# A change to a kernel

A Trainium2 kernel in raw Bass. Each change is traced through the code before it is run; then its result is given, and at the end why.

## The inputs

From the reference program:

~~~python
kernel_name = 'mk_decoder_preln_d1_seqx_r4_af5c03'
~~~

The reference program's inputs, by name, type and shape:

~~~text
x: float32 [8, 256, 512]
ctx_2048: float32 [8, 256, 512]
L0_attn_Wq: float32 [512, 512]
L0_attn_Wkv: float32 [512, 512]
L0_attn_Wo: float32 [512, 512]
L0_attn_bo: float32 [512]
L0_xattn_ssm_kernel: float32 [32, 512]
L0_xattn_D: float32 [32]
L0_ffn_gate_w: float32 [64, 512]
L0_ffn_e_bias: float32 [64]
L0_ffn_w1: float32 [64, 256, 512]
L0_ffn_w2: float32 [64, 512, 256]
L0_ffn_shared_up_w: float32 [1024, 512]
L0_ffn_shared_down_w: float32 [512, 1024]
~~~

## The kernel

This version passes the check below. Parts that the changes do not touch are left out, as marked.

~~~python
import numpy as np
from contextlib import ExitStack
import concourse.bass as bass
from concourse import mybir
P = 128
B, S, D = 8, 256, 512
T = B * S
NT = T // P
DC = D // P
H, KVH, HD = 16, 8, 32
NEG = -1e9
WIN, GLOB = 128, 64
PAIRS = B // 2
QB = 3
SH, SD = 32, 8
NPAIR = 36
E, K, NG, TKG, CAP, I = 64, 6, 8, 4, 128, 256
SHD = 1024
ROWS = T + P
XW = D + E
EPS = 1e-5
TILES3 = list(range(1, NT, 2)) + list(range(0, NT, 2))
NBANK = 8
class Fills:
    def __init__(self, before, names, times=1):
        self.before, self.at, per = list(before), {}, [0] * NBANK
        for name, bank in names:
            assert name not in self.at, name
            self.at[name] = (bank, per[bank])
            per[bank] += 1
        self.per = per
        self.after = [a + times * b for a, b in zip(before, per)]
    def bank(self, name):
        return self.at[name][0]
    def free(self, name, i=0):
        bank, n = self.at[name]
        return (self.before[bank] + n + 1) + i * self.per[bank]
    def drained(self, name, i=0):
        return self.free(name, i) + 1
    def all_drained(self, bank):
        return self.after[bank] + 1
    def filled(self, name, i=0):
        bank, n = self.at[name]
        return (self.before[bank] + n + 1) + i * self.per[bank]
def program(nc, a, out):
    f32, u32 = mybir.dt.float32, mybir.dt.uint32
    ALU, ACT, AX = mybir.AluOpType, mybir.ActivationFunctionType, mybir.AxisListType
    V, G, A, TE = nc.vector, nc.gpsimd, nc.scalar, nc.tensor
    ds = bass.ds
    toep = nc.dram_tensor("toeplitz_rows", (SH, P + D), f32, kind="Internal").ap()
    xrows = nc.dram_tensor("token_rows", (ROWS, XW), f32, kind="Internal").ap()
    ctx = ExitStack()
    with ctx:
        def sb(name, shape, dt=f32):
            return ctx.enter_context(nc.sbuf_tensor(name, shape, dt))
        def sem(name):
            return ctx.enter_context(nc.semaphore(name))
        X = sb("residual", [P, NT, D])
        QT2 = sb("features_T", [P, DC, T])
        x3T = QT2
        ident = sb("ident", [P, P])
# ... lines 62 to 76 left out
        AREA = 34400
        arena = sb("arena", [P, AREA])
        place = [0]
        def carve(shape, at=None, rows=P):
            n = int(np.prod(shape))
            if at is not None:
                place[0] = at
            v = arena[0:rows, place[0]:place[0] + n]
            place[0] += n
            assert place[0] <= AREA, place[0]
            if len(shape) > 1:
                names = "abcde"[:len(shape)]
                v = v.rearrange(f"p ({' '.join(names)}) -> p {' '.join(names)}",
                                **{c: s for c, s in zip(names, shape)})
            return v
        wq = carve([DC, D], at=0)
        wkv = carve([DC, D])
        wo = carve([DC, D])
# ... lines 95 to 106 left out
        vkey = carve([2, QB, D // 2])
        prob = carve([2, KVH, QB, P])
        pT = carve([KVH, QB, P])
        negmax = carve([2, KVH, QB])
        rowsum = carve([2, KVH, QB])
        rinv = carve([2, KVH, QB])
        inv_s = carve([64])
        asum = carve([4])
        edec = carve([4])
        cgate = carve([3])
        spare = QT2[:].rearrange("p c t -> p (c t)")
        kbd = spare[:, 0:3072].rearrange("p (b c g t) -> p b c g t", b=2, c=2, g=4)
        tq = spare[:, 3072:3072 + 3 * D].rearrange("p (m d) -> p m d", m=3)
        tk = spare[:, 3072 + 3 * D:3072 + 9 * D // 2].rearrange("p (m d) -> p m d", m=3)
        osb = spare[:, 5376:6912].rearrange("p (b q d) -> p b q d", b=2, q=QB)
        oT = carve([2, 4, S])
        NTR = 4
        tring = carve([NTR, D], at=0)
        cring = carve([NTR, DC * B, 12])
        O2 = carve([DC, B, S])
        kvb = carve([NTR, DC * B, NPAIR], at=11904)
# ... lines 128 to 132 left out
        NW = 4
# ... lines 134 to 139 left out
        NX = 4
        x3 = carve([NX, D], at=0)
        W = carve([NT, E], at=9216)
# ... lines 143 to 161 left out
        UE = 8
# ... lines 163 to 169 left out
        ps = ctx.enter_context(nc.psum_tensor("ps", [P, NBANK, 512], f32))
        full = [sem(f"bank{k}_filled") for k in range(NBANK)]
        empt = [sem(f"bank{k}_drained") for k in range(NBANK)]
# ... lines 173 to 184 left out
        asum_ready = sem("asum_ready")
        edec_ready = sem("edec_ready")
        cgate_ready = sem("cgate_ready")
        tq_ready = sem("rope_cos_part_ready")
        rope_ready = sem("rope_ready")
        max_ready = sem("row_max_ready")
        prob_ready = sem("prob_ready")
        stats2_ready = sem("ln2_stats_ready")
        rstd2_ready = sem("ln2_rstd_ready")
        xl2_ready = sem("xl2_ready")
        head_loaded = [sem(f"head_slot{k}_loaded") for k in range(NTR)]
        kv_ready = sem("kv_products_ready")
        qx_ready = sem("q_cyclic_ready")
# ... lines 198 to 226 left out
        turn = [0]
        def rot(*fills):
            for f in fills:
                names.append((f, turn[0] % NBANK))
                turn[0] += 1
        def scores(b, c):
            rot(*[("s", b, c, q) for q in range(QB)])
        def prepared_fills(part):
            rot(*{"xT": [("xT", u) for u in range(4)],
                  "qk": [(f, m) for m in range(3) for f in "qk"],
                  "kqT": [(f, m) for m in range(3) for f in ("kT", "qT")]}[part])
        def pair_fills(more):
# ... lines 239 to 243 left out
            if more:
                prepared_fills("xT")
            rot(*[("pT", 0, 1, q) for q in range(QB)])
            scores(1, 1)
            if more:
                prepared_fills("qk")
            rot(*[("pv", 0, q) for q in range(QB)])
            rot(*[("pT", 1, 0, q) for q in range(QB)])
            rot(*[("pT", 1, 1, q) for q in range(QB)])
            rot(("mean", 0), *[("oT", 0, c) for c in range(2)])
            if more:
                prepared_fills("kqT")
            rot(*[("pv", 1, q) for q in range(QB)])
            rot(("mean", 1), ("wo", 0, 0), *[("oT", 1, c) for c in range(2)])
            rot(("wo", 0, 1), ("wo", 1, 0), ("wo", 1, 1))
        for part in ("xT", "qk", "kqT"):
            prepared_fills(part)
        FA0 = Fills([0] * NBANK, names)
        names = []
        pair_fills(True)
        FA = Fills(FA0.after, names, PAIRS - 1)
        names = []
        pair_fills(False)
        FA1 = Fills(FA.after, names)
        FQ = Fills(FA1.after, [(("x2T", t), 4 + t % 4) for t in range(NT)])
# ... lines 269 to 272 left out
        FC = Fills(FQ.after, names)
# ... lines 274 to 277 left out
        FS = Fills(FC.after, names)
        FE = Fills(FS.after, [(("xgT", s), s % 2) for s in range(UE)] + [(("h", s), 2 + s % 2) for s in range(UE)]
# ... lines 280 to 283 left out
        def _(sp):
# ... lines 285 to 300 left out
            sp.dma_start(toep[:], kpad[:]).then_inc(toep_written, 16)
            sp.wait_ge(full[FA1.bank(("vlo",))], FA1.filled(("vlo",)))
            sp.wait_ge(toep_written, 16)
            toep_v = bass.AP(toep.tensor, 1, [[P + D, SH], [1, P], [1, D]])
# ... lines 305 to 325 left out
        def _(pool):
# ... lines 327 to 333 left out
            G.drain()
            G.affine_select(out=ident[:], in_=ident[:], compare_op=ALU.not_equal, fill=1.0, base=0,
                            pattern=[[-1, P]], channel_multiplier=1).then_inc(consts_ready, 1)
            def ln1_rstd(i):
                pool.wait_ge(stats_ready, i + 1)
                G.tensor_tensor(rstd1[:], rstd1[:], minus_half[:, 0:4], ALU.pow).then_inc(rstd_ready, 1)
            def prepare(F, n, i):
                pool.wait_ge(xln_ready, i * 4 + 4)
                G.tensor_tensor(X[:, ds(i * 4, 4), :], X[:, ds(i * 4, 4), :],
                                bo.unsqueeze(1).broadcast_to((P, 4, D)), ALU.add).then_inc(bo_added, 1)
                for m in range(3):
                    cos = rope[:, min(m, 1), 0, :]
                    for f in "kq":
                        pool.wait_ge(empt[F.bank((f, m))], F.drained((f, m), n))
                    G.tensor_tensor(tk[:, m, :].rearrange("p (h d) -> p h d", d=HD),
                                    ks[:, m, :].rearrange("p (h d) -> p h d", d=HD),
                                    cos.unsqueeze(1).broadcast_to((P, KVH, HD)), ALU.mult)
                    G.tensor_tensor(tq[:, m, :].rearrange("p (h d) -> p h d", d=HD),
                                    qs[:, m, :].rearrange("p (h d) -> p h d", d=HD),
                                    cos.unsqueeze(1).broadcast_to((P, H, HD)), ALU.mult).then_inc(tq_ready, 1)
            ln1_rstd(0)
            pool.wait_ge(tables_loaded, 16 * 4)
            prepare(FA0, 0, 0)
            pool.wait_ge(small_loaded, 32)
            G.tensor_tensor(kpad[:, P:P + 1], kpad[:, P:P + 1], dcol[:], ALU.add).then_inc(pad_ready, 1)
            with pool.Fori(0, PAIRS - 1) as i:
                ln1_rstd(i + 1)
                prepare(FA, i, i + 1)
            def pair_products(s, i):
                pool.wait_ge(head_loaded[s], i * 32 + 32)
                pool.wait_ge(conv_filled[s], i + 1)
                c = cring[:, s, :, :]
                G.tensor_tensor(kvb[:, s, :, 0:32].rearrange("p m (d i) -> p m d i", d=4),
                                c[:, :, 0:SD].unsqueeze(2).broadcast_to((P, DC * B, 4, SD)),
                                bass.AP(c.tensor, c.offset, [list(c.ap[0]), [12, DC * B], [1, 4], [1, SD]]),
                                ALU.mult)
                G.tensor_tensor(kvb[:, s, :, 32:36], c[:, :, 0:4], c[:, :, 4:8], ALU.mult).then_inc(kv_ready, 1)
            def half_sums(s, i):
                pool.wait_ge(conv_used[s], i + 2)
                pv = prodb[:, s % 2, 2 * B:, :, :].rearrange("p m j k -> p (m j) k")
                G.tensor_tensor(halfsum[:, s % 2].rearrange("p m j k -> p (m j) k"), pv[:, :, 0:4], pv[:, :, 4:8],
                                ALU.add).then_inc(half_ready, 1)
# ... lines 376 to 409 left out
            def gather(s):
                pool.indirect_dma_start(xg[:, s, :], None, xrows, bass.IndirectOffsetOnAxis(ap=idxg[:, s:s + 1], axis=0))\
                    .then_inc(xg_loaded[s], 16)
            def scatter(s, i, before):
                pool.wait_ge(y_ready[s % 2], i * (UE // 2) + (s // 2 + 2))
                if before is not None:
                    pool.wait_ge(added, before)
                    pool.sem_inc(scatter_landed, 1)
                pool.indirect_dma_start(out, bass.IndirectOffsetOnAxis(ap=idxs[:, s % 2:s % 2 + 1], axis=0),
                                        ysb[:, s % 2, :], None, compute_op=ALU.add).then_inc(added, 16)
            def scatter_tile(i):
                pool.wait_ge(tile_ready, i + 2)
                pool.wait_ge(added, i * (16 * (UE + 1)) + 16 * UE)
                pool.sem_inc(scatter_landed, 1)
                pool.indirect_dma_start(out, bass.IndirectOffsetOnAxis(ap=idxt[:, 0:1], axis=0),
                                        ytile, None, compute_op=ALU.add).then_inc(added, 16)
# ... lines 426 to 440 left out
        def _(act):
            def load(dst, name, s):
                act.dma_start(dst, a[name]).then_inc(s, 16)
            load(wq, "wq", w_loaded)
            load(wkv, "wkv", w_loaded)
# ... lines 446 to 450 left out
            load(dcol[:], "skip", small_loaded)
            def evacuate(fills, name, i, dst, src, scale=None):
                bank = fills.bank(name)
                act.wait_ge(full[bank], fills.filled(name, i))
                kw = {} if scale is None else {"scale": scale}
                A.activation(dst, src, ACT.Copy, **kw).then_inc(empt[bank], 1)
            def quad(bank, rows=P):
                return ps[0:rows, bank, :].rearrange("p (c t) -> p c t", c=4)
            def exps(b, c, i):
                for q in range(QB):
                    act.wait_ge(max_ready, i * 12 + ((2 * b + c) * QB + q + 1))
                    for k in range(4 * c, 4 * c + 4):
                        ins = A.activation(prob[:, b, k, q, :], prob[:, b, k, q, :], ACT.Exp,
                                           bias=negmax[:, b, k, q:q + 1], scale=1.0,
                                           accum_out=rowsum[:, b, k, q:q + 1])
                    ins.then_inc(prob_ready, 1)
            def probs_T(F, n, b, c):
                for q in (0, 2):
                    name = ("pT", b, c, q)
                    evacuate(F, name, n, pT[:, 4 * c:4 * c + 4, q, :], quad(F.bank(name)))
            def attended_T(F, n, b):
                for c in range(2):
                    name = ("oT", b, c)
                    evacuate(F, name, n,
                             oT[:, b, 2 * c:2 * c + 2, 64:S].rearrange("p r (q t) -> p q r t", q=QB),
                             ps[:, F.bank(name), 0:3 * P].rearrange("p (q r t) -> p q r t", q=QB, r=2))
            def gate_exps(i):
                act.wait_ge(asum_ready, i + 1)
                A.activation(edec, asum, ACT.Exp, scale=-1.0).then_inc(edec_ready, 1)
            def tokens_T(F, n):
                for u in range(4):
                    name = ("xT", u)
                    src = quad(F.bank(name))
                    if u == 2:
                        act.wait_ge(full[F.bank(name)], F.filled(name, n))
                        A.activation(xlnT[:, :, 1, 64:P], src[:, :, 0:64], ACT.Copy)
                        A.activation(xlnT[:, :, 1, 0:64], src[:, :, 64:P], ACT.Copy).then_inc(empt[F.bank(name)], 1)
                    else:
                        evacuate(F, name, n, xlnT[:, :, {0: 0, 1: 2, 3: 3}[u], :], src)
            def lower_v(F, n):
                bank = F.bank(("vlo",))
                act.wait_ge(full[bank], F.filled(("vlo",), n))
                A.activation(vlo, ps[:, bank, :].rearrange("p (b d) -> p b d", b=2), ACT.Copy)
                for b in range(2):
                    rows = slice(64, P) if b == 0 else slice(0, 64)
                    for q in (1, 2):
                        ins = A.activation(vkey[0:64, b, q, :], ps[rows, bank, b * 256:(b + 1) * 256], ACT.Copy)
                ins.then_inc(empt[bank], 1)
            def qk(F, n, i):
                act.wait_ge(cgate_ready, i + 1)
                for m in range(3):
                    evacuate(F, ("q", m), n, qs[:, m, :], ps[:, F.bank(("q", m)), :], scale=cgate[:, m:m + 1])
                    evacuate(F, ("k", m), n, ks[:, m, :], ps[:, F.bank(("k", m)), 0:D // 2])
            def qk_T(F, n):
                bank = F.bank(("kT", 0))
                act.wait_ge(full[bank], F.filled(("kT", 0), n))
                for g in range(4):
                    rows = slice(32 * g, 32 * g + 32)
                    ins = A.activation(kbd[rows, :, :, g, 0:64],
                                       ps[rows, bank, 0:2 * P].rearrange("p (c b t) -> p b c t", c=2, b=2), ACT.Copy)
                ins.then_inc(empt[bank], 1)
                for m in range(3):
                    evacuate(F, ("qT", m), n, qT[:, m, :, :, :].rearrange("p n k t -> p k n t"),
                             quad(F.bank(("qT", m))).rearrange("p k (n t) -> p k n t", n=2))
            def attention(F, n, i, more):
                exps(0, 0, i)
                exps(0, 1, i)
                lower_v(F, n)
                probs_T(F, n, 0, 0)
                if more:
                    tokens_T(F, n)
                probs_T(F, n, 0, 1)
                exps(1, 0, i)
                if more:
                    gate_exps(i + 1)
                exps(1, 1, i)
                if more:
                    qk(F, n, i + 1)
                probs_T(F, n, 1, 0)
                probs_T(F, n, 1, 1)
                attended_T(F, n, 0)
                if more:
                    qk_T(F, n)
                attended_T(F, n, 1)
            tokens_T(FA0, 0)
            gate_exps(0)
            qk(FA0, 0, 0)
            qk_T(FA0, 0)
            with act.Fori(0, PAIRS - 1) as i:
                attention(FA, i, i, True)
# ... lines 541 to 551 left out
            with act.Fori(0, SH // NTR) as i:
                for s in range(NTR):
                    h = i * NTR + s
                    act.wait_ge(conv_used[s], i + 1)
                    A.activation(qx[:, s, :, 0:SD], qv[:, :, ds(h * SD, SD)], ACT.Copy)
                    A.activation(qx[:, s, :, SD:12], qv[:, :, ds(h * SD, 4)], ACT.Copy).then_inc(qx_ready, 1)
            for t in range(0, NT, 2):
                evacuate(FC, ("o", t), 0, oeven[:, t // 2, :], ps[:, FC.bank(("o", t)), :])
# ... lines 560 to 562 left out
            for k in range(2):
                act.wait_ge(full[2 + k], FC.filled(("logit", k)))
                A.activation(t1[:, 8 * k:8 * k + 8, :], ps[:, 2 + k, :].rearrange("p (t e) -> p t e", e=E),
                             ACT.Exp, scale=-1.0).then_inc(empt[2 + k], 1)
            out_v = out[0:T, :].rearrange("(t p) d -> p t d", p=P)
            act.dma_start(out_v[:, NT // 2:, :], X[:, NT // 2:, :]).then_inc(out_written, 16)
            for k in range(NX):
                act.wait_ge(x3_written[k], 16 * (NT // NX))
            for c in range(2):
                for j in range(SHD // P):
                    bank = FS.bank(("up", c, j))
                    act.wait_ge(full[bank], FS.filled(("up", c, j)))
                    A.activation(hid[:, c % 2, j, :], ps[:, bank, :], ACT.Relu).then_inc(empt[bank], 1)
            for c in range(2):
                act.wait_ge(empt[FS.bank(("dn", c, 3))], FS.drained(("dn", c, 3)))
                act.dma_start(out_v[:, 4 * c:4 * c + 4, :], X[:, 4 * c:4 * c + 4, :]).then_inc(out_written, 16)
            with act.Fori(0, E // UE) as i:
                for s in range(UE):
                    evacuate(FE, ("xgT", s), i, xgT[:, s % 2, :, :], quad(FE.bank(("xgT", s))))
                    if s in (2, 4):
                        k = s // 2 - 1
                        if k == 0:
                            act.wait_ge(empt[7], FE.free(("tile_dn",), i))
                        act.wait_ge(full[6], FE.filled(("tile_up", k), i))
                        A.activation(htile[:, 4 * k:4 * k + 4, :].rearrange("p j t -> p (j t)"), ps[:, 6, :], ACT.Relu).then_inc(empt[6], 1)
                    bank = FE.bank(("h", s))
                    act.wait_ge(full[bank], FE.filled(("h", s), i))
                    act.wait_ge(hsq_ready, i * UE + max(s, 1))
                    A.activation(hrel[:, s % 2, :, :].rearrange("p c t -> p (c t)"), ps[:, bank, 0:2 * P], ACT.Relu)\
                     .then_inc(empt[bank], 1)
        @block.vector
        def _(dve):
            def heads(v):
                return v.rearrange("p (h d) -> p h d", d=HD)
            def scores_out(F, n, b, c):
                for q in range(QB + 1):
                    if q < QB:
                        bank = F.bank(("s", b, c, q))
                        dve.wait_ge(full[bank], F.filled(("s", b, c, q), n))
                        V.scalar_tensor_tensor(prob[:, b, 4 * c:4 * c + 4, q, :],
                                               ps[:, bank, :].rearrange("p (g t) -> p g t", g=4),
                                               1.0 / np.sqrt(HD).astype(np.float32).item(),
                                               bias[:, 4 * c:4 * c + 4, q, :],
                                               op0=ALU.mult, op1=ALU.add).then_inc(empt[bank], 1)
                    if q:
                        dve.wait_ge(empt[F.bank(("s", b, c, q - 1))], F.drained(("s", b, c, q - 1), n))
                        V.tensor_reduce(negmax[:, b, 4 * c:4 * c + 4, q - 1], prob[:, b, 4 * c:4 * c + 4, q - 1, :],
                                        axis=AX.X, op=ALU.max, negate=True).then_inc(max_ready, 1)
            def probs_T(F, n, b, c):
                name = ("pT", b, c, 1)
                bank = F.bank(name)
                dve.wait_ge(full[bank], F.filled(name, n))
                V.tensor_copy(pT[:, 4 * c:4 * c + 4, 1, :], ps[:, bank, :].rearrange("p (g t) -> p g t", g=4))\
                 .then_inc(empt[bank], 1)
            def inverse_sums(b, i):
                dve.wait_ge(prob_ready, i * 12 + (2 * b + 2) * QB)
                V.reciprocal(rinv[:, b, :, :], rowsum[:, b, :, :])
                V.drain()
            def attended(F, n, b):
                for q in range(QB):
                    bank = F.bank(("pv", b, q))
                    dve.wait_ge(full[bank], F.filled(("pv", b, q), n))
                    V.tensor_tensor(heads(osb[:, b, q, :]), heads(ps[:, bank, 0:D // 2]),
                                    rinv[:, b, :, q:q + 1].broadcast_to((P, KVH, HD)), ALU.mult)\
                     .then_inc(empt[bank], 1)
            def mean_rows(F, n, b):
                bank = F.bank(("mean", b))
                dve.wait_ge(full[bank], F.filled(("mean", b), n))
                V.tensor_copy(oT[:, b, :, 0:64].rearrange("p (c r) t -> p c r t", c=2),
                              ps[:, bank, 0:P].rearrange("p (c t) -> p c t", c=2).unsqueeze(2)
                              .broadcast_to((P, 2, 2, 64))).then_inc(empt[bank], 1)
            def project(F, n, b, h, i):
                bank = F.bank(("wo", b, h))
                if b == 0 and h == 0:
                    dve.wait_ge(bo_added, i + 1)
                dve.wait_ge(full[bank], F.filled(("wo", b, h), n))
                xt = X[:, ds(i * 4 + (2 * b + h), 1), :].rearrange("p t d -> p (t d)")
                V.tensor_tensor(xt, xt, ps[:, bank, :], ALU.add).then_inc(empt[bank], 1)
            def ln2_stats(F, n, b, h, i):
                bank = F.bank(("wo", b, h))
                dve.wait_ge(empt[bank], F.drained(("wo", b, h), n))
                V.bn_stats(stats[:, ds(i * 4 + (2 * b + h), 1), :].rearrange("p t d -> p (t d)"),
                           X[:, ds(i * 4 + (2 * b + h), 1), :].rearrange("p t d -> p (t d)"))
            def ln1_stats(i):
                dve.wait_ge(x_loaded, i * 16 + 32)
                for u in range(4):
                    V.bn_stats(stats1[:, u, :], X[:, ds(i * 4 + u, 1), :].rearrange("p t d -> p (t d)"))
                V.drain()
                for u in range(4):
                    V.bn_aggr(meanvar1[:, u, :], stats1[:, u, :])
                V.drain()
                V.tensor_scalar(rstd1[:], meanvar1[:, :, 1], EPS, None, ALU.add).then_inc(stats_ready, 1)
            def ln1(i):
                dve.wait_ge(rstd_ready, i + 1)
                for u in range(4):
                    V.tensor_scalar(xln[:, u, :], X[:, ds(i * 4 + u, 1), :].rearrange("p t d -> p (t d)"),
                                    meanvar1[:, u, 0:1], rstd1[:, u:u + 1], ALU.subtract, ALU.mult)\
                     .then_inc(xln_ready, 1)
            def gate_sums():
                V.drain()
                V.tensor_reduce(asum, xln, axis=AX.X, op=ALU.add, apply_absolute_value=True).then_inc(asum_ready, 1)
            def query_gate(i):
                dve.wait_ge(edec_ready, i + 1)
                V.tensor_scalar(edec, edec, 1.0, None, ALU.add)
                V.drain()
                V.reciprocal(cgate[0:64, 0:1], edec[64:P, 0:1])
                V.reciprocal(cgate[64:P, 0:1], edec[64:P, 2:3])
                V.reciprocal(cgate[:, 1:2], edec[:, 1:2])
                V.reciprocal(cgate[:, 2:3], edec[:, 3:4]).then_inc(cgate_ready, 1)
            def upper_v(F, n):
                bank = F.bank(("vhi",))
                dve.wait_ge(full[bank], F.filled(("vhi",), n))
                v = ps[:, bank, :].rearrange("p (b d) -> p b d", b=2)
                V.tensor_copy(vkey[:, :, 0, :], v)
                V.tensor_copy(vkey[64:P, :, 1, :], v[64:P])
                V.tensor_copy(vkey[64:P, :, 2, :], v[0:64]).then_inc(empt[bank], 1)
            def rotate(F, n, m, i):
                sin = rope[:, min(m, 1), 1, :]
                for f in "kq":
                    dve.wait_ge(empt[F.bank((f, m))], F.drained((f, m), n))
                for src, dst, heads_of in ((ks, kr, KVH), (qs, qr, H)):
                    for lo, hi in ((0, 16), (16, 0)):
                        V.tensor_tensor(heads(dst[:, m, :])[:, :, lo:lo + 16], heads(src[:, m, :])[:, :, hi:hi + 16],
                                        sin[:, lo:lo + 16].unsqueeze(1).broadcast_to((P, heads_of, 16)), ALU.mult)
                V.drain()
                dve.wait_ge(tq_ready, i * 3 + m + 1)
                V.tensor_tensor(kr[:, m, :], kr[:, m, :], tk[:, m, :], ALU.add)
                V.tensor_tensor(qr[:, m, :], qr[:, m, :], tq[:, m, :], ALU.add).then_inc(rope_ready, 1)
            def upper_keys(F, n):
                for b in range(2):
                    name = ("kT", 1 + b)
                    bank = F.bank(name)
                    dve.wait_ge(full[bank], F.filled(name, n))
                    for g in range(4):
                        rows = slice(32 * g, 32 * g + 32)
                        ins = V.tensor_copy(kbd[rows, b, :, g, 64:192],
                                            ps[rows, bank, 0:2 * P].rearrange("p (c t) -> p c t", c=2))
                    ins.then_inc(empt[bank], 1)
            def attention(F, n, i, more):
                scores_out(F, n, 0, 0)
                scores_out(F, n, 0, 1)
                if more:
                    ln1_stats(i + 1)
                upper_v(F, n)
                if more:
                    ln1(i + 1)
                probs_T(F, n, 0, 0)
                scores_out(F, n, 1, 0)
                if more:
                    gate_sums()
                probs_T(F, n, 0, 1)
                scores_out(F, n, 1, 1)
                inverse_sums(0, i)
                if more:
                    query_gate(i + 1)
                    for m in range(3):
                        rotate(F, n, m, i + 1)
                attended(F, n, 0)
                probs_T(F, n, 1, 0)
                probs_T(F, n, 1, 1)
                mean_rows(F, n, 0)
                if more:
                    upper_keys(F, n)
                inverse_sums(1, i)
                attended(F, n, 1)
                mean_rows(F, n, 1)
                tiles = ((0, 0), (0, 1), (1, 0), (1, 1))
                for k in range(4):
                    project(F, n, *tiles[k], i)
                    if k:
                        ln2_stats(F, n, *tiles[k - 1], i)
                ln2_stats(F, n, 1, 1, i)
# ... lines 735 to 751 left out
            for t in range(NT):
                if t >= 4:
                    dve.wait_ge(full[FQ.bank(("x2T", t - 4))], FQ.filled(("x2T", t - 4)))
                V.tensor_scalar(xl2[:, t % 4, :], X[:, t, :], meanvar[:, t, 0:1], rstd[:, t:t + 1],
                                ALU.subtract, ALU.mult).then_inc(xl2_ready, 1)
# ... lines 757 to 773 left out
            def head_sums(s, i):
                dve.wait_ge(conv_used[s], i + 2)
                o = O2.rearrange("p l b s -> p (l b) s")[:, :, ds((i * NTR + s) * SD, SD)]
                V.tensor_reduce(o[:, 0:2 * B, :], prodb[:, s % 2, 0:2 * B], axis=AX.X, op=ALU.add)
                dve.wait_ge(half_ready, i * NTR + s + 1)
                V.tensor_reduce(o[:, 2 * B:, :], halfsum[:, s % 2], axis=AX.X, op=ALU.add).then_inc(conv_done, 1)
# ... lines 780 to 790 left out
            def ln3_stats(t):
                if t % 2:
                    dve.wait_ge(empt[FC.bank(("o", t))], FC.drained(("o", t)))
                else:
                    dve.wait_ge(even_added, t // 2 + 1)
                V.bn_stats(stats[:, t, :], X[:, t, :])
            def ln3_variances(tiles):
                V.drain()
                for t in tiles:
                    V.bn_aggr(meanvar[:, t, :], stats[:, t, :])
                V.drain()
                g = tiles[0]
                V.tensor_scalar(rstd[:].rearrange("p (k g) -> p g k", g=2)[:, g, :],
                                meanvar[:].rearrange("p (k g) s -> p g k s", g=2)[:, g, :, 1], EPS, None,
                                ALU.add).then_inc(stats3_ready, 1)
# ... lines 806 to 934 left out
            def best_keys(dst, src, rounds=range(CAP // 8)):
                for r in rounds:
                    V.max(dst[:, 8 * r:8 * r + 8], src)
                    V.drain()
                    if r < CAP // 8 - 1:
                        V.match_replace(src, dst[:, 8 * r:8 * r + 8], src, 0.0)
                        V.drain()
            def shared_out(c, j):
                bank = FS.bank(("dn", c, j))
                dve.wait_ge(full[bank], FS.filled(("dn", c, j)))
                V.tensor_tensor(X[:, 4 * c + j, :], X[:, 4 * c + j, :], ps[:, bank, :], ALU.add)\
                 .then_inc(empt[bank], 1)
# ... lines 947 to 971 left out
            def hidden_squared(s, i):
                bank = FE.bank(("h", s))
                dve.wait_ge(empt[bank], FE.drained(("h", s), i))
                V.tensor_tensor(hsq[:, s % 2, :, :], hrel[:, s % 2, :, :], hrel[:, s % 2, :, :], ALU.mult)\
                 .then_inc(hsq_ready, 1)
# ... lines 977 to 1004 left out
        def _(pe):
            def fill(fills, name, i=0):
                bank = fills.bank(name)
                pe.wait_ge(empt[bank], fills.free(name, i))
                return bank
            def wait_drained(F, n, names, then):
                latest = {}
                for name in names:
                    bank, turn = F.at[name]
                    if bank not in latest or turn > F.at[latest[bank]][1]:
                        latest[bank] = name
                for bank, name in latest.items():
                    if bank != F.bank(then):
                        pe.wait_ge(empt[bank], F.drained(name, n))
            def product(out_ap, pairs):
                for n, (lhsT, rhs) in enumerate(pairs):
                    ins = TE.matmul(out_ap, lhsT, rhs, start=(n == 0), stop=(n == len(pairs) - 1))
                return ins
            def probs_T(F, n, b, c, i):
                for q in range(QB):
                    pe.wait_ge(prob_ready, i * 12 + ((2 * b + c) * QB + q + 1))
                    bank = fill(F, ("pT", b, c, q), n)
                    for g in range(4):
                        ins = TE.transpose(ps[:, bank, g * P:(g + 1) * P], prob[:, b, 4 * c + g, q, :], ident[:])
                    ins.then_inc(full[bank], 1)
            def scores(F, n, b, c):
                for q in range(QB):
                    bank = fill(F, ("s", b, c, q), n)
                    m, half = (0, b) if q == 0 else (1 + b, q - 1)
                    keys = (kbd[:, b, c, :, 64:192],
                            kbd[:, b, c, :, :].rearrange("p g (n t) -> p g n t", t=64)[:, :, 0:3:2, :],
                            kbd[:, b, c, :, 0:P])[q]
                    TE.matmul(ps[:, bank, :], qT[:, m, half, 2 * c:2 * c + 2, :], keys, start=True, stop=True)\
                        .then_inc(full[bank], 1)
            def attend(F, n, b):
                wait_drained(F, n, [("pT", b, c, q) for c in range(2) for q in range(QB)], ("pv", b, 0))
                for q in range(QB):
                    bank = fill(F, ("pv", b, q), n)
                    for k in range(KVH):
                        ins = TE.matmul(ps[:, bank, k * HD:(k + 1) * HD], pT[:, k, q, :],
                                        vkey[:, b, q, k * HD:(k + 1) * HD], start=True, stop=True)
                    ins.then_inc(full[bank], 1)
            def mean_rows(F, n, b):
                bank = fill(F, ("mean", b), n)
                for c in range(2):
                    ins = product(ps[:, bank, c * 64:(c + 1) * 64],
                                  [(vlo[:, b, c * P:(c + 1) * P], inv_s), (vkey[:, b, 0, c * P:(c + 1) * P], inv_s)])
                ins.then_inc(full[bank], 1)
            def attended_T(F, n, b):
                wait_drained(F, n, [("pv", b, q) for q in range(QB)], ("oT", b, 0))
                for c in range(2):
                    bank = fill(F, ("oT", b, c), n)
                    for q in range(QB):
                        ins = TE.transpose(ps[:, bank, q * P:(q + 1) * P], osb[:, b, q, c * P:(c + 1) * P], ident[:])
                    ins.then_inc(full[bank], 1)
            def project(F, n, b, h):
                if h == 0:
                    wait_drained(F, n, [("mean", b), ("oT", b, 0), ("oT", b, 1)], ("wo", b, 0))
                bank = fill(F, ("wo", b, h), n)
                product(ps[:, bank, :], [(oT[:, b, k, h * P:(h + 1) * P], wo[:, k, :]) for k in range(4)])\
                    .then_inc(full[bank], 1)
            pe.wait_ge(consts_ready, 1)
            tokens = (lambda c: xlnT[:, c, 0:2, :].rearrange("p u t -> p (u t)")[:, 64:64 + P],
                      lambda c: xlnT[:, c, 2, :], lambda c: xlnT[:, c, 3, :])
            def tokens_in(F, n, i):
                for u in range(4):
                    pe.wait_ge(xln_ready, i * 4 + u + 1)
                    bank = fill(F, ("xT", u), n)
                    for c in range(DC):
                        ins = TE.transpose(ps[:, bank, c * P:(c + 1) * P], xln[:, u, c * P:(c + 1) * P], ident[:])
                    ins.then_inc(full[bank], 1)
            def qk(F, n):
                wait_drained(F, n, [("xT", u) for u in range(4)], ("q", 0))
                for m in range(3):
                    for f, w, width in (("q", wq, D), ("k", wkv, D // 2)):
                        bank = fill(F, (f, m), n)
                        product(ps[:, bank, 0:width], [(tokens[m](c), w[:, c, 0:width]) for c in range(DC)])\
                            .then_inc(full[bank], 1)
            def values(F, n):
                for name, rows in (("vhi", tokens[1:]), ("vlo", [lambda c, b=b: xlnT[:, c, b, :] for b in range(2)])):
                    bank = fill(F, (name,), n)
                    for b in range(2):
                        ins = product(ps[:, bank, b * 256:(b + 1) * 256],
                                      [(rows[b](c), wkv[:, c, D // 2:D]) for c in range(DC)])
                    ins.then_inc(full[bank], 1)
            def qk_T(F, n, i):
                for m in range(3):
                    pe.wait_ge(rope_ready, i * 3 + m + 1)
                    bank = fill(F, ("kT", m), n)
                    for c in range(2):
                        ins = TE.transpose(ps[:, bank, c * P:(c + 1) * P], kr[:, m, c * P:(c + 1) * P], ident[:])
                    ins.then_inc(full[bank], 1)
                    bank = fill(F, ("qT", m), n)
                    for k in range(4):
                        ins = TE.transpose(ps[:, bank, k * P:(k + 1) * P], qr[:, m, k * P:(k + 1) * P], ident[:])
                    ins.then_inc(full[bank], 1)
            def qk_T_out(F, n):
                for m in range(3):
                    for f in ("kT", "qT"):
                        pe.wait_ge(empt[F.bank((f, m))], F.drained((f, m), n))
            def attention(F, n, i, more):
                scores(F, n, 0, 0)
                scores(F, n, 0, 1)
                values(F, n)
                probs_T(F, n, 0, 0, i)
                scores(F, n, 1, 0)
                if more:
                    tokens_in(F, n, i + 1)
                probs_T(F, n, 0, 1, i)
                scores(F, n, 1, 1)
                if more:
                    qk(F, n)
                attend(F, n, 0)
                probs_T(F, n, 1, 0, i)
                probs_T(F, n, 1, 1, i)
                mean_rows(F, n, 0)
                attended_T(F, n, 0)
                if more:
                    qk_T(F, n, i + 1)
                attend(F, n, 1)
                mean_rows(F, n, 1)
                project(F, n, 0, 0)
                attended_T(F, n, 1)
                project(F, n, 0, 1)
                project(F, n, 1, 0)
                project(F, n, 1, 1)
                if more:
                    qk_T_out(F, n)
            tokens_in(FA0, 0, 0)
# ... lines 1134 to 1141 left out
            def convolve(s, i):
                pe.wait_ge(head_loaded[s], i * 32 + 32)
                pe.wait_ge(kv_ready, i * NTR + s + 1)
                pe.wait_ge(conv_used[(s + 2) % NTR], i + (s // 2 + 1))
                for lt in range(DC):
                    ins = product(ps[:, 4 * (s % 2) + lt, 0:B * NPAIR],
                                  [(tring[:, s, (lt - mt) * P:(lt - mt + 1) * P],
                                    kvb[:, s, mt * B:(mt + 1) * B, :].rearrange("p b n -> p (b n)"))
                                   for mt in range(lt + 1)])
                ins.then_inc(conv_filled[s], 1)
# ... lines 1152 to 1177 left out
            def logits(t):
                name = ("x3T", t)
                pe.wait_ge(empt[FC.bank(name)], FC.drained(name))
                bank = fill(FC, ("logit", t // 8))
                ins = product(ps[:, bank, (t % 8) * E:(t % 8 + 1) * E],
                              [(x3T[:, c, t * P:(t + 1) * P], gwT[:, c, :]) for c in range(DC)])
                if t in (NT // 2 - 2, NT - 2):
                    ins.then_inc(full[bank], 1)
# ... lines 1186 to 1195 left out
            def shared_up(c, js):
                for j in js:
                    bank = fill(FS, ("up", c, j))
                    product(ps[:, bank, :], [(suT[:, k, j * P:(j + 1) * P], x3T[:, k, c * 512:(c + 1) * 512])
                                             for k in range(DC)]).then_inc(full[bank], 1)
            def shared_down(c, js):
                pe.wait_ge(hid_ready, (c + 1) * (SHD // P))
                for j in js:
                    bank = fill(FS, ("dn", c, j))
                    product(ps[:, bank, :], [(hid[:, c % 2, k, j * P:(j + 1) * P], sdT[:, k, :])
                                             for k in range(SHD // P)]).then_inc(full[bank], 1)
# ... lines 1207 to 1222 left out
            def tokens_T(s, i):
                pe.wait_ge(xg_loaded[s], i * 16 + 16)
                bank = fill(FE, ("xgT", s), i)
                for c in range(DC):
                    ins = TE.transpose(ps[:, bank, c * P:(c + 1) * P], xg[:, s, c * P:(c + 1) * P], ident[:])
                ins.then_inc(full[bank], 1)
            def hidden(s, i):
                pe.wait_ge(empt[FE.bank(("xgT", s))], FE.drained(("xgT", s), i))
                pe.wait_ge(wexp_loaded[s % NW], i * (16 * UE // NW) + (16 * (s // NW) + 16))
                bank = fill(FE, ("h", s), i)
                for j in range(2):
                    ins = product(ps[:, bank, j * P:(j + 1) * P],
                                  [(wring[:, s % NW, c * I + j * P:c * I + (j + 1) * P], xgT[:, s % 2, c, :])
                                   for c in range(DC)])
                ins.then_inc(full[bank], 1)
            def outputs(s, i):
                pe.wait_ge(hsq_ready, i * UE + (s + 2))
                pe.wait_ge(y_ready[s % 2], i * (UE // 2) + (s // 2 + 1))
                product(ps[:, 4 + s % 2, :], [(hsq[:, s % 2, j, :], wring[:, s % NW, DC * I + j * D:DC * I + (j + 1) * D])
                                              for j in range(2)]).then_inc(y_filled[s], 1)
# ... lines 1243 to 1278 left out
def constants():
# ... lines 1280 to 1297 left out
    tri = np.tile((np.arange(8)[None, :] < np.arange(8)[:, None]).astype(f).reshape(1, 64), (P, 1))
    return rope, bias, tri
def kernel(x, ctx_2048, L0_attn_Wq, L0_attn_Wkv, L0_attn_Wo, L0_attn_bo, L0_xattn_ssm_kernel, L0_xattn_D,
# ... lines 1301 to 1303 left out
    C = np.ascontiguousarray
# ... lines 1305 to 1307 left out
    wo = np.asarray(L0_attn_Wo).reshape(2, 4, 2, HD, D).transpose(0, 2, 1, 3, 4).reshape(D, D)
# ... lines 1309 to 1325 left out
    aps = {n: nc.dram_tensor(n, v.shape, mybir.dt.from_np(v.dtype), kind="ExternalInput").ap()
           for n, v in arrays.items()}
    out = nc.dram_tensor("out", (ROWS, D), mybir.dt.float32, kind="ExternalOutput").ap()
# ... lines 1329 to 1332 left out
~~~

## The check

Each version is built for the chip and then run in the instruction-level simulator with its race detector on. The run must end, and the outputs must be finite and agree with the reference within bounds. A version can fail by a data race, a semaphore race, a deadlock, NaN or inf, wrong values, a read of memory that it has not written, or a refusal by the build. The simulator fills memory that was never written with NaN and refuses most reads of bytes that still belong to an earlier tile.

## Change 1, to the kernel above

~~~diff
--- before.py
+++ after.py
@@ -118,7 +118,6 @@
         kbd = spare[:, 0:3072].rearrange("p (b c g t) -> p b c g t", b=2, c=2, g=4)
         tq = spare[:, 3072:3072 + 3 * D].rearrange("p (m d) -> p m d", m=3)
         tk = spare[:, 3072 + 3 * D:3072 + 9 * D // 2].rearrange("p (m d) -> p m d", m=3)
-        osb = spare[:, 5376:6912].rearrange("p (b q d) -> p b q d", b=2, q=QB)
         oT = carve([2, 4, S])
         NTR = 4
         tring = carve([NTR, D], at=0)
@@ -188,6 +187,8 @@
         tq_ready = sem("rope_cos_part_ready")
         rope_ready = sem("rope_ready")
         max_ready = sem("row_max_ready")
+        inverse_ready = sem("inverse_row_sums_ready")
+        exp_ready = sem("exponentials_ready")
         prob_ready = sem("prob_ready")
         stats2_ready = sem("ln2_stats_ready")
         rstd2_ready = sem("ln2_rstd_ready")
@@ -247,15 +248,14 @@
             scores(1, 1)
             if more:
                 prepared_fills("qk")
-            rot(*[("pv", 0, q) for q in range(QB)])
+            rot(*[("pv", 0, c, q) for c in range(2) for q in range(QB)])
             rot(*[("pT", 1, 0, q) for q in range(QB)])
             rot(*[("pT", 1, 1, q) for q in range(QB)])
-            rot(("mean", 0), *[("oT", 0, c) for c in range(2)])
+            rot(("mean", 0))
             if more:
                 prepared_fills("kqT")
-            rot(*[("pv", 1, q) for q in range(QB)])
-            rot(("mean", 1), ("wo", 0, 0), *[("oT", 1, c) for c in range(2)])
-            rot(("wo", 0, 1), ("wo", 1, 0), ("wo", 1, 1))
+            rot(*[("pv", 1, c, q) for c in range(2) for q in range(QB)])
+            rot(("mean", 1), *[("wo", b, h) for b in range(2) for h in range(2)])
         for part in ("xT", "qk", "kqT"):
             prepared_fills(part)
         FA0 = Fills([0] * NBANK, names)
@@ -337,10 +337,11 @@
             def ln1_rstd(i):
                 pool.wait_ge(stats_ready, i + 1)
                 G.tensor_tensor(rstd1[:], rstd1[:], minus_half[:, 0:4], ALU.pow).then_inc(rstd_ready, 1)
-            def prepare(F, n, i):
+            def add_bias(i):
                 pool.wait_ge(xln_ready, i * 4 + 4)
                 G.tensor_tensor(X[:, ds(i * 4, 4), :], X[:, ds(i * 4, 4), :],
                                 bo.unsqueeze(1).broadcast_to((P, 4, D)), ALU.add).then_inc(bo_added, 1)
+            def rotate(F, n):
                 for m in range(3):
                     cos = rope[:, min(m, 1), 0, :]
                     for f in "kq":
@@ -351,14 +352,31 @@
                     G.tensor_tensor(tq[:, m, :].rearrange("p (h d) -> p h d", d=HD),
                                     qs[:, m, :].rearrange("p (h d) -> p h d", d=HD),
                                     cos.unsqueeze(1).broadcast_to((P, H, HD)), ALU.mult).then_inc(tq_ready, 1)
+            def softmax(b, c, i):
+                pool.wait_ge(inverse_ready, i * 4 + (2 * b + c + 1))
+                for q in range(QB):
+                    e = prob[:, b, 4 * c:4 * c + 4, q, :]
+                    G.tensor_tensor(e, e, rinv[:, b, 4 * c:4 * c + 4, q:q + 1].broadcast_to((P, 4, P)), ALU.mult)\
+                     .then_inc(prob_ready, 1)
+            def attention(F, n, i, more):
+                softmax(0, 0, i)
+                softmax(0, 1, i)
+                if more:
+                    ln1_rstd(i + 1)
+                softmax(1, 0, i)
+                softmax(1, 1, i)
+                if more:
+                    rotate(F, n)
+                    add_bias(i + 1)
             ln1_rstd(0)
             pool.wait_ge(tables_loaded, 16 * 4)
-            prepare(FA0, 0, 0)
+            rotate(FA0, 0)
+            add_bias(0)
             pool.wait_ge(small_loaded, 32)
             G.tensor_tensor(kpad[:, P:P + 1], kpad[:, P:P + 1], dcol[:], ALU.add).then_inc(pad_ready, 1)
             with pool.Fori(0, PAIRS - 1) as i:
-                ln1_rstd(i + 1)
-                prepare(FA, i, i + 1)
+                attention(FA, i, i, True)
+            attention(FA1, 0, PAIRS - 1, False)
             def pair_products(s, i):
                 pool.wait_ge(head_loaded[s], i * 32 + 32)
                 pool.wait_ge(conv_filled[s], i + 1)
@@ -463,17 +481,21 @@
                         ins = A.activation(prob[:, b, k, q, :], prob[:, b, k, q, :], ACT.Exp,
                                            bias=negmax[:, b, k, q:q + 1], scale=1.0,
                                            accum_out=rowsum[:, b, k, q:q + 1])
-                    ins.then_inc(prob_ready, 1)
+                    ins.then_inc(exp_ready, 1)
             def probs_T(F, n, b, c):
                 for q in (0, 2):
                     name = ("pT", b, c, q)
                     evacuate(F, name, n, pT[:, 4 * c:4 * c + 4, q, :], quad(F.bank(name)))
-            def attended_T(F, n, b):
-                for c in range(2):
-                    name = ("oT", b, c)
-                    evacuate(F, name, n,
-                             oT[:, b, 2 * c:2 * c + 2, 64:S].rearrange("p r (q t) -> p q r t", q=QB),
-                             ps[:, F.bank(name), 0:3 * P].rearrange("p (q r t) -> p q r t", q=QB, r=2))
+            def attended(F, n, b):
+                for q in range(QB):
+                    name = ("pv", b, 0, q)
+                    bank = F.bank(name)
+                    act.wait_ge(full[bank], F.filled(name, n))
+                    for g in range(4):
+                        rows = slice(32 * g, 32 * g + 32)
+                        ins = A.activation(oT[rows, b, 0:2, 64 * (q + 1):64 * (q + 2)],
+                                           ps[rows, bank, g * P:(g + 1) * P].rearrange("p (r t) -> p r t", r=2), ACT.Copy)
+                    ins.then_inc(empt[bank], 1)
             def gate_exps(i):
                 act.wait_ge(asum_ready, i + 1)
                 A.activation(edec, asum, ACT.Exp, scale=-1.0).then_inc(edec_ready, 1)
@@ -526,12 +548,12 @@
                 exps(1, 1, i)
                 if more:
                     qk(F, n, i + 1)
+                attended(F, n, 0)
                 probs_T(F, n, 1, 0)
                 probs_T(F, n, 1, 1)
-                attended_T(F, n, 0)
                 if more:
                     qk_T(F, n)
-                attended_T(F, n, 1)
+                attended(F, n, 1)
             tokens_T(FA0, 0)
             gate_exps(0)
             qk(FA0, 0, 0)
@@ -614,17 +636,19 @@
                 dve.wait_ge(full[bank], F.filled(name, n))
                 V.tensor_copy(pT[:, 4 * c:4 * c + 4, 1, :], ps[:, bank, :].rearrange("p (g t) -> p g t", g=4))\
                  .then_inc(empt[bank], 1)
-            def inverse_sums(b, i):
-                dve.wait_ge(prob_ready, i * 12 + (2 * b + 2) * QB)
-                V.reciprocal(rinv[:, b, :, :], rowsum[:, b, :, :])
-                V.drain()
+            def inverse_sums(b, c, i):
+                dve.wait_ge(exp_ready, i * 12 + (2 * b + c + 1) * QB)
+                V.reciprocal(rinv[:, b, 4 * c:4 * c + 4, :], rowsum[:, b, 4 * c:4 * c + 4, :]).then_inc(inverse_ready, 1)
             def attended(F, n, b):
                 for q in range(QB):
-                    bank = F.bank(("pv", b, q))
-                    dve.wait_ge(full[bank], F.filled(("pv", b, q), n))
-                    V.tensor_tensor(heads(osb[:, b, q, :]), heads(ps[:, bank, 0:D // 2]),
-                                    rinv[:, b, :, q:q + 1].broadcast_to((P, KVH, HD)), ALU.mult)\
-                     .then_inc(empt[bank], 1)
+                    name = ("pv", b, 1, q)
+                    bank = F.bank(name)
+                    dve.wait_ge(full[bank], F.filled(name, n))
+                    for g in range(4):
+                        rows = slice(32 * g, 32 * g + 32)
+                        ins = V.tensor_copy(oT[rows, b, 2:4, 64 * (q + 1):64 * (q + 2)],
+                                            ps[rows, bank, g * P:(g + 1) * P].rearrange("p (r t) -> p r t", r=2))
+                    ins.then_inc(empt[bank], 1)
             def mean_rows(F, n, b):
                 bank = F.bank(("mean", b))
                 dve.wait_ge(full[bank], F.filled(("mean", b), n))
@@ -701,8 +725,10 @@
             def attention(F, n, i, more):
                 scores_out(F, n, 0, 0)
                 scores_out(F, n, 0, 1)
+                inverse_sums(0, 0, i)
                 if more:
                     ln1_stats(i + 1)
+                inverse_sums(0, 1, i)
                 upper_v(F, n)
                 if more:
                     ln1(i + 1)
@@ -712,7 +738,8 @@
                     gate_sums()
                 probs_T(F, n, 0, 1)
                 scores_out(F, n, 1, 1)
-                inverse_sums(0, i)
+                inverse_sums(1, 0, i)
+                inverse_sums(1, 1, i)
                 if more:
                     query_gate(i + 1)
                     for m in range(3):
@@ -723,7 +750,6 @@
                 mean_rows(F, n, 0)
                 if more:
                     upper_keys(F, n)
-                inverse_sums(1, i)
                 attended(F, n, 1)
                 mean_rows(F, n, 1)
                 tiles = ((0, 0), (0, 1), (1, 0), (1, 1))
@@ -1037,29 +1063,21 @@
                     TE.matmul(ps[:, bank, :], qT[:, m, half, 2 * c:2 * c + 2, :], keys, start=True, stop=True)\
                         .then_inc(full[bank], 1)
             def attend(F, n, b):
-                wait_drained(F, n, [("pT", b, c, q) for c in range(2) for q in range(QB)], ("pv", b, 0))
-                for q in range(QB):
-                    bank = fill(F, ("pv", b, q), n)
-                    for k in range(KVH):
-                        ins = TE.matmul(ps[:, bank, k * HD:(k + 1) * HD], pT[:, k, q, :],
-                                        vkey[:, b, q, k * HD:(k + 1) * HD], start=True, stop=True)
-                    ins.then_inc(full[bank], 1)
+                for c in range(2):
+                    wait_drained(F, n, [("pT", b, c, q) for q in range(QB)], ("pv", b, c, 0))
+                    for q in range(QB):
+                        bank = fill(F, ("pv", b, c, q), n)
+                        TE.matmul(ps[:, bank, :], vkey[:, b, q, c * P:(c + 1) * P], pT[:, 4 * c:4 * c + 4, q, :],
+                                  start=True, stop=True).then_inc(full[bank], 1)
             def mean_rows(F, n, b):
                 bank = fill(F, ("mean", b), n)
                 for c in range(2):
                     ins = product(ps[:, bank, c * 64:(c + 1) * 64],
                                   [(vlo[:, b, c * P:(c + 1) * P], inv_s), (vkey[:, b, 0, c * P:(c + 1) * P], inv_s)])
                 ins.then_inc(full[bank], 1)
-            def attended_T(F, n, b):
-                wait_drained(F, n, [("pv", b, q) for q in range(QB)], ("oT", b, 0))
-                for c in range(2):
-                    bank = fill(F, ("oT", b, c), n)
-                    for q in range(QB):
-                        ins = TE.transpose(ps[:, bank, q * P:(q + 1) * P], osb[:, b, q, c * P:(c + 1) * P], ident[:])
-                    ins.then_inc(full[bank], 1)
             def project(F, n, b, h):
                 if h == 0:
-                    wait_drained(F, n, [("mean", b), ("oT", b, 0), ("oT", b, 1)], ("wo", b, 0))
+                    wait_drained(F, n, [("mean", b)] + [("pv", b, c, q) for c in range(2) for q in range(QB)], ("wo", b, 0))
                 bank = fill(F, ("wo", b, h), n)
                 product(ps[:, bank, :], [(oT[:, b, k, h * P:(h + 1) * P], wo[:, k, :]) for k in range(4)])\
                     .then_inc(full[bank], 1)
@@ -1118,13 +1136,11 @@
                 probs_T(F, n, 1, 0, i)
                 probs_T(F, n, 1, 1, i)
                 mean_rows(F, n, 0)
-                attended_T(F, n, 0)
                 if more:
                     qk_T(F, n, i + 1)
                 attend(F, n, 1)
                 mean_rows(F, n, 1)
                 project(F, n, 0, 0)
-                attended_T(F, n, 1)
                 project(F, n, 0, 1)
                 project(F, n, 1, 0)
                 project(F, n, 1, 1)
~~~

### Trace

1. Hunks in diff order.
 - `osb` view removed; the other carves keep their offsets, since `osb` lay in `spare`.
 - Semaphores `inverse_ready` and `exp_ready` added.
 - `pair_fills`: `pv` becomes (b, c, q), six per b; the `oT` fills go; the four `wo` come last.
 - Pool: `prepare` split into `add_bias` and `rotate`; `softmax` and `attention` added, with a call for FA1.
 - ACT: `exps` increments `exp_ready`; `attended` copies c=0 blocks of PSUM to `oT` and stands before `probs_T(1,*)`.
 - DVE: `inverse_sums(b,c,i)` without drain; `attended` copies c=1 blocks; calls moved.
 - PE: `attend` is one matmul per (c, q); `attended_T` removed; `project` waits on the `pv` names.

2. Is the new product the old value? Stationary `vkey[:, b, q, c*P:(c+1)*P]` is 128x128 and moving `pT[:, 4*c:4*c+4, q, :]` is 128x512. The output has rows (kv head g, dim 32) and columns (g', 128 queries). Only g = g' is wanted. Rows 32g to 32g+32 and columns g*128 to (g+1)*128 are exactly what both copies take. The old path put transposed (r t) columns at `oT[:, b, 2c+r, 64+64q+t]`. The new one writes `oT[rows, b, 0:2 or 2:4, 64(q+1):64(q+2)]`. For q=0 that is 64:128, for q=2 192:256, so S=256 is filled and `mean_rows` keeps 0:64. The layouts agree.

3. Is normalisation intact? Formerly row sums scaled the output with queries on partitions. Now `e` of shape (P,4,P) is multiplied by `rinv[:, b, 4c:4c+4, q:q+1]`, queries still on partitions before the transpose. The factor is applied once, since DVE `attended` is now a plain copy. Off-diagonal products are finite and unread.

4. Operand rules. The matmul output is 512 fp32, one bank, with `start=True, stop=True`, so no group shares it. Pool touches only SBUF. ACT and DVE read PSUM on 32-row ranges starting at 0, 32, 64, 96, and both sides are (32,2,64). All are legal.

5. Do fill names follow PE order? The first names are partly left out (pair_fills); counting s00, s01, vhi, vlo, pT00, s10 as PE issues them gives turns 0-13. Then xT 14-17, pT01 18-20, s11 21-23, qk 24-29, pv0 30-35, pT10 36-38, pT11 39-41, mean0 42, kqT 43-48, pv1 49-54, mean1 55, wo 56-59. PE `attention` issues the same sequence, c outside q in both `pv` loops. FA0 uses 16 turns, so FA starts at bank 0 and FA1 at turn 76, bank 4. Later tables derive from `.after`.

6. Could a bank reuse deadlock in FA? pv(0,0,0..2) use banks 6,7,0 after s11_1, s11_2, q0; pv(0,1,*) use 1,2,3 after k0,q1,k1, which ACT `qk` drains before it enters `attended`. pT10 uses 4,5,6 after q2,k2,pv(0,0,0): ACT drains that last one in `attended(0)`, which precedes its `probs_T(1,0)`. pT11 uses 7,0,1 after pv(0,0,1), pv(0,0,2), pv(0,1,0), the last drained by DVE `attended(0)`, before its `probs_T`. mean0 in bank 2 follows pv(0,1,1). kT0 in 3 follows pv(0,1,2). pv1 in banks 1-6 follows pT11_2, mean0, kT0, qT0, kT1, qT1. wo in 0-3 follows qT2, pv(1,0,0..2). Each drain stands in its engine's order before anything that PE issues later, so none blocks.

7. Could the new chain form a cycle? PE `probs_T(0,0)` needs Pool `softmax(0,0)`, which needs DVE `inverse_sums(0,0)`, which stands behind s00 and s01; PE issued both already. It needs ACT `exps(0,0)`, first in ACT's list. Pool's `ln1_rstd(i+1)` waits for `ln1_stats(i+1)`, placed before `inverse_sums(0,1)`, and DVE waits on rstd only in `ln1`, after it. `inverse_sums(1,1)` needs `exps(1,1)`, before ACT's `qk`; that needs `gate_exps` earlier and `s11`. ACT `qk` needs `cgate_ready`, which DVE posts after the inverses. DVE `rotate` needs Pool `rotate`, placed after softmax(1,1), whose inputs are already posted. No cycle results. In FA1 every consumer list is monotone in PE order.

8. Counts. `exp_ready` rises 12 per pair; DVE waits 3, 6, 9, 12, and 39 to 48 at i=3. `inverse_ready` rises 4 per pair; Pool waits 1-4, and 13-16 last. `prob_ready` rises 12 per pair, now from Pool in b, c, q order, which matches PE's waits 1..12 and 37..48. Pool runs three loop trips and one final call, so four pairs. Each semaphore has one incrementing engine.

9. Is `prob` read by Pool after ACT has written it? DVE waits for all three q of the half, then increments on the reciprocal's completion, and Pool waits for that. Each Q7 core works on its own partitions, as the Trainium skill's GPSIMD page says, and the wait covers the whole tile. The removed `V.drain()` guarded a DVE read of `rinv` that no longer exists; Pool reads it behind the semaphore.

10. Reuse of `rinv`, `rowsum`, `prob`, `negmax` in the next pair? PE scores of pair i+1 follow its waits on all twelve `prob_ready`, hence after all Pool reads. DVE writes `prob` and `negmax` only after those fills, ACT then writes `rowsum`, and DVE then `rinv`. All ordered.

11. `pT` has no b dimension. Is it overwritten under `attend(0)`? pT10 fills come after those matmuls on PE, and MATMULs complete in program order by the Trainium skill's TensorE page, so evacuations follow the reads. `attend` waits for pT(b,c,*) per c; a bank skipped because it equals `then` is covered by `fill`. For `vkey`, xT0 and xT1 refill the vhi and vlo banks 6 and 7 in FA. In FA1 pT01 refills banks 2 and 3, so both copies are finished.

12. `oT`: `project(0,0)` waits for mean0 in bank 2, and pv banks 6,7,1,3; bank 0 (pv002) falls to the wo fill. `project(1,0)` has wo in bank 2, whose pv(1,0,1) the fill covers. The next pair's writes wait for pv fills issued after these projects.

13. Moved `add_bias(i+1)` still waits for `xln_ready`, and `project` waits for `bo_added` i+1. `qs` and `ks` are rewritten only after `cgate_ready` of the next pair, behind DVE's wait on `tq_ready`. Later arena overlays rest partly on left-out lines; their offsets did not move.

14. Weighing: no fault found. The riskiest access is Pool's in-place scaling of `prob`, between ACT's exp and PE's transpose; `pool.wait_ge(inverse_ready, i * 4 + (2 * b + c + 1))` and the `prob_ready` increment close it. The remaining doubt is in unseen lines using old names. The forecast is a pass.

Verdict before the run: it passes the check (chance of passing: 89 in 100).

### Result

The version passed the check.

## Why change 1 passed

A near version deadlocked:

~~~text
DeadlockException: Deadlock detected!
simulate(): machine quiescent with 20 timeline(s) still parked — deadlock:
  core 0 I-119: parked on SemWait { wait: SyncWait { sync_type: semaphore, id: 103, ant_name: Some("bank3_filled"), wait_mode: sem_ge_imm, wait_value: Some(27), wait_reg: None }, receive_overhead_ns: 0 }
  core 0 I-1718: parked on SemWait { wait: SyncWait { sync_type: semaphore, id: 100, ant_name: Some("bank0_filled"), wait_mode: sem_ge_reg, wait_value: None, wait_reg: Some("DVE_tmp_1715") }, receive_overhead_ns: 7 }
[cut]
~~~

From that version to this one:

~~~diff
--- before.py
+++ after.py
@@ -549,7 +549,7 @@
                 if more:
                     qk(F, n, i + 1)
+                attended(F, n, 0)
                 probs_T(F, n, 1, 0)
                 probs_T(F, n, 1, 1)
-                attended(F, n, 0)
                 if more:
                     qk_T(F, n)
~~~

The easiest break is bank 6 inside `pair_fills(True)`. The 60 fills of a trip put `("pv", 0, 0, 0)` at turn 30, bank 6, and `("pT", 1, 0, 2)` at turn 38, bank 6. PE's `fill` for the latter waits until ACT has drained the former. In this version ACT runs `attended(F, n, 0)` before `probs_T(F, n, 1, 0)`, so the drain comes first.

In the near version ACT enters `probs_T(F, n, 1, 0)` first. It waits for `("pT", 1, 0, 2)` to be filled, while PE waits for the drain that only ACT's later `attended` gives: a cycle in the first trip.

The message does not print PE or ACT (cut), but its two lines fit. `bank0_filled` with a DVE register is likely DVE's `probs_T` wait for `("pT", 1, 1, 1)`, turn 40, bank 0, which PE issues after the stuck fill. `bank3_filled` at 27 is SP's wait for FA1's `("vlo",)`: turn 83, bank 3, with 2 + 3·8 fills before it, plus 1. SP is only a bystander.

The rule comes from the code: an engine must drain a bank before it waits for a fill that PE issues behind that bank's reuse.

On a chip. No chip run of this version is shown, and a pass in the simulator leaves that open.

The trace in hindsight. The forecast was right. Step 6 decided it: it names "ACT drains that last one in `attended(0)`, which precedes its `probs_T(1,0)`", the very order that the near version reverses. Its banks recount correctly: pT10 in 4, 5, 6; pT11 in 7, 0, 1; mean0 in 2; pv1 in 1 to 6.



Step 5 rested on left-out lines of `pair_fills` for turns 0 to 13; the 27 in the message confirms FA1's `("vlo",)` at turn 83 in bank 3. Step 13 left later overlays partly to unseen lines, and step 14 doubted old names there; the pass settles both for the simulator.

To carry over. When a change alters the sequence of fills over rotating PSUM banks, recompute each fill's bank and check that every engine drains a bank's previous fill before it waits for the next fill of that bank.
